# A change to a kernel

A Trainium2 kernel in raw Bass. Each change is traced through the code before it is run; then its result is given, and at the end why.

## The inputs

The reference program's inputs, by name, type and shape:

~~~text
x: float32 [256, 1024]
src: int32 [8192]
dst: int32 [8192]
L0_gnn_W_hh: float32 [2048, 1024]
L0_gnn_b_hh: float32 [1024]
L0_gnn_W_oo: float32 [2048, 1024]
L0_gnn_b_oo: float32 [1024]
L0_gnn_W_ho: float32 [2048, 1024]
L0_gnn_b_ho: float32 [1024]
L0_gnn_W_a: float32 [1024, 1]
L0_gnn_b_a: float32 [1]
L0_gnn_W_hn: float32 [2048, 1024]
L0_gnn_b_hn: float32 [1024]
L0_gnn_W_on: float32 [2048, 1024]
L0_gnn_b_on: float32 [1024]
L0_ffn_hasher_w: float32 [32, 1024]
L0_ffn_keys: float32 [256, 32]
L0_ffn_values_down: float32 [256, 1024, 32]
L0_ffn_values_up: float32 [256, 32, 1024]
L0_ffn_scale: float32 [1]
~~~

## The kernel

This version passes the check below. Parts that the changes do not touch are left out, as marked.

~~~python
from contextlib import ExitStack
import concourse.bass as bass
from concourse import mybir
from concourse.alu_op_type import AluOpType as ALU
F32 = mybir.dt.float32
F32R = mybir.dt.float32r
BF16 = mybir.dt.bfloat16
F16 = mybir.dt.float16
I32 = mybir.dt.int32
U32 = mybir.dt.uint32
ACT = mybir.ActivationFunctionType
RMAX = bass.bass_isa.ReduceOp.max
P = 128
N = 256
NT = N // P
D = 1024
C = D // P
HALF = 512
NH = 64
TURNED = 2 * N
TURNED_OWN = TURNED + P
E = 8192
ET = E // P
HEAD = 6
FIRST_TILE = [0, 1, HEAD]
JT = ET - HEAD
NBK = 16
WN = JT + NBK
COLS = HEAD + WN
IN_NF = 32
IN_RAW = 16
CHUNK = 4
REGS = 8
EARLY = 3
ROW = 80
CHUNKS = (JT + CHUNK - 1) // CHUNK
STACK_BASE = (0, 64, 128, 192)
STACK_HI = (0, 64, 0, 64)
STACK_BLOCK = (0, 1, 2, 3)
PART = 16
ACT_WINDOWS = 64
HELD = 5
POOL_TURN = {38: 25, 47: 41}
XP = 256
PD = 32
TOPK = 4
GX = 16
NG = XP // GX
UNIT = 4096
WUNITS = 20
SLOT_W = WUNITS // 2
LAST = SLOT_W + NG - 1
EPS = 1e-5
NEVER = -3.0e38
BLOCKS = GX * PD // P
def gnn_ffn(nc, x, src, dst, W_hh, b_hh, W_oo, b_oo, W_ho, b_ho, W_a, b_a, W_hn, b_hn, W_on, b_on,
            hasher_w, keys, values_down, values_up, scale, out):
    ctx = ExitStack()
    with ctx:
        def sb(name, shape, dt=F32, where=ctx):
            return where.enter_context(nc.sbuf_tensor(name, shape, dt))
        def sem(name):
            return ctx.enter_context(nc.semaphore(name))
# ... lines 64 to 69 left out
            keep = sb("keep", [P, 5, JT], F32, beneath)
        xt = sb("xt", [P, NT, D])
        wa_b = xt[:, 1, :]
        nf = sb("nf", [P, NT, D])
        nT = sb("nT", [P, C, TURNED_OWN], F32R)
        iota = sb("iota", [P, N])
        iota16 = sb("iota16", [P, N], F16)
        small = sb("small", [P, 48])
        node, block_pos, rel_neg, spare, row_no, scale_b, ba_b = (
            small[:, a:b] for a, b in ((0, 2), (2, 6), (6, 7), (7, 8), (8, 9), (9, 10), (10, 11)))
        sel_ones = small[0:5, 11:12]
        ident = sb("ident", [P, P])
        ident16 = sb("ident16", [P, P], F16)
        ones16 = sb("ones16", [P, P], F16)
        below16 = sb("below16", [P, P], F16)
        sel = sb("sel", [5, 5, P], F32R)
        with ExitStack() as beside:
# ... lines 87 to 93 left out
        ex = sb("ex", [P, COLS])
        ex_16 = sb("ex_16", [P, COLS], F16)
        ex_lo = sb("ex_lo", [P, COLS])
        idx_col = sb("idx_col", [P, 2, ET])
        slot_idx = sb("slot_idx", [P, 2, WN])
        slot_idx16 = sb("slot_idx16", [P, 2, WN], F16)
        bucket_first = sb("bucket_first", [P, NBK])
        stats = sb("stats", [P, NT, 2, 6])
        mv = sb("mv", [P, NT, 2])
        ln = sb("ln", [P, 5, NT])
        with ExitStack() as first:
            ohx = sb("ohx", [P, 2, 8, P], F32R, first)
            idx_b = sb("idx_b", [P, 2, HEAD * P], I32, first)
            chunk_row = sb("chunk_row", [P, 2, CHUNK, P], F16, first)
            chunk_col = sb("chunk_col", [P, 2, CHUNK, 2 * WN], F16, first)
        with ExitStack() as routing:
            sim = sb("sim", [P, NT, XP], F32, routing)
            rtmp = sb("rtmp", [P, 2, XP], F32, routing)
            gT_last_hi = sb("gT_last_hi", [P, BLOCKS, N], F32R, routing)
            gT_last_lo = sb("gT_last_lo", [P, BLOCKS, N], F32R, routing)
        pen = sb("pen", [P, WN, NH], BF16)
        oh_src = sb("oh_src", [P, WN, NH], F16)
        with ExitStack() as early:
            idx_rows = sb("idx_rows", [ET, 2, P], I32, early)
            idx_rowf = sb("idx_rowf", [ET, 2, P], F32, early)
            bias = sb("bias", [5, D], F32, early)
        with ExitStack() as edge:
            tab_src = sb("tab_src", [P, 4, D], F32R, edge)
            with ExitStack() as sorting:
                block2 = sb("block2", [P, 2, JT], F32, sorting)
                bucket = sb("bucket", [P, JT], F32, sorting)
                in_bucket = sb("in_bucket", [P, NBK, JT], F16, sorting)
                count16 = sb("count16", [JT, NBK], F16, sorting)
                earlier = sb("earlier", [JT, NBK, JT], F16, sorting)
                total = sb("total", [P, NBK], F32, sorting)
                total_i = sb("total_i", [P, NBK], I32, sorting)
                windows = sb("windows", [P, 3, NBK], F32, sorting)
                place = sb("place", [P, NBK, JT], F32, sorting)
                slot = sb("slot", [P, JT], F32, sorting)
                slot_i = sb("slot_i", [P, 3, JT], I32, sorting)
            tab_dst = sb("tab_dst", [P, 4, D], F32R, edge)
            with ExitStack() as looped:
                node_tail = sb("node_tail", [P, WN - IN_NF - IN_RAW, P], BF16, looped)
            chunk_gap = sb("chunk_gap", [P, CHUNK, WN], F16, edge)
            part_idx = sb("part_idx", [P, 2, WN], F16, edge)
            head_gap = sb("head_gap", [P, 4, P], F16, edge)
        fold = nf[:, 0, :]
        node_first = nf[:].rearrange("p t n -> p (t n)").bitcast(BF16).rearrange("p (w e) -> p w e", e=P)
        node_last = raw[:, 1, 0:D].bitcast(BF16).rearrange("p (w e) -> p w e", e=P)
        def node_hot(w, count=1):
            kept, at = ((node_first, w) if w < IN_NF else (node_tail, w - IN_NF) if w < WN - IN_RAW
                        else (node_last, w - (WN - IN_RAW)))
            some = kept[:, at:at + count, :]
            return some[:, 0, :] if count == 1 else some
        pen_head = segall
        gap = segall[:].bitcast(F16)
        ex_hi = logit
        win_block = (ex, ex_lo)
        same = peak[:, 0:NH].bitcast(F16).rearrange("p (s n) -> p s n", s=2)
        win_row = win_rows[64:65, :, :]
        head_pick = ohx[:, 1, 0:4, :].rearrange("p a e -> p (a e)")
# ... lines 155 to 192 left out
        ps = ctx.enter_context(nc.psum_tensor("ps", [P, 8 * HALF], F32))
        def bank(b, n=1):
            return ps[:, b * HALF:(b + n) * HALF]
        def pairs_hl(b):
            return bank(4 + b)[0:NH, :].rearrange("p (k a n) -> p k a n", k=4, a=2)
# ... lines 198 to 232 left out
        headdst_pool = sem("headdst_pool")
# ... lines 234 to 242 left out
        permuted = sem("permuted")
# ... lines 244 to 311 left out
        def pair_of(i):
            return (2, 0, 1, 2, 0, 2)[i]
        def rows(w, half, quarter):
            v = w[half * D:(half + 1) * D, :].rearrange("(c p) n -> p c n", c=C)
            return v[:, 4 * quarter:4 * quarter + 4, :]
# ... lines 317 to 322 left out
        def half(t, s, j, down=False):
            flat = t[:, s, j * UNIT // 2:(j + 1) * UNIT // 2]
            if not down:
                return flat
            if t is raw:
                return t[:, s, :].rearrange("p (n c w) -> p c n w", n=GX, c=C)[:, 4 * j:4 * j + 4, :, :]
            return flat.rearrange("p (c n w) -> p c n w", c=4, n=GX)
        def rows_hi(aT, c, t):
            return aT[:, c, NH:NH + P] if t == 0 else aT[:, c, N:N + P]
        def rows_lo(aT, c, t):
            if t:
                return aT[:, c, N + P:N + 2 * P]
            return aT[:, c, 2 * N:2 * N + P]
        def all_lo_first(aT, cs=slice(0, C)):
            return aT[:, cs, 0:N].rearrange("p c (a n) -> p c a n", n=NH)[:, :, 0:4:3, :]
        def halves(cn):
            return cn.rearrange("p c (a n) -> p c a n", n=NH)
        def table_pieces(h, t):
            return (slice(0, HALF), slice(HALF, D)) if h and t else (slice(0, D),)
        def pieces_before(k, h, t, n):
            return 10 * (k - 1) + 4 * h + 2 * (t + n)
# ... lines 344 to 394 left out
        def _(pool):
            made = [0]
            def constant(ins):
                made[0] += 1
                ins.then_inc(consts, 1)
                pool.wait_ge(consts, made[0])
            nc.gpsimd.memset(ident[:], 0.0).then_inc(pool_chain, 1)
            nc.gpsimd.memset(sel_ones[:], 1.0).then_inc(pool_chain, 1)
            pool.wait_ge(pool_chain, 2)
            constant(nc.gpsimd.affine_select(out=ident[:], in_=ident[:], compare_op=ALU.not_equal, fill=1.0,
                                             base=0, pattern=[[-1, P]], channel_multiplier=1))
# ... lines 406 to 417 left out
            for b in range(4):
                for part in (0, NH):
                    constant(nc.gpsimd.iota(block_pos[part:part + NH, b:b + 1], pattern=[[0, 1]], base=b * NH,
                                            channel_multiplier=1, allow_small_or_imprecise_dtypes=True))
            for part in (0, NH):
                constant(nc.gpsimd.iota(rel_neg[part:part + NH, :], pattern=[[0, 1]], base=-1,
                                        channel_multiplier=-1, allow_small_or_imprecise_dtypes=True))
            constant(nc.gpsimd.tensor_copy(ident16[:], ident[:]))
            constant(nc.gpsimd.memset(ones16[:], 1.0))
            constant(nc.gpsimd.affine_select(out=below16[:], in_=ones16[:], compare_op=ALU.is_gt, fill=0.0,
                                             base=0, pattern=[[1, P]], channel_multiplier=-1))
            pool.wait_ge(first_batch, 32)
            for a in range(2):
                for j, number in enumerate((row_no[:, 0:1], node[:, 1:2])):
                    last = nc.gpsimd.tensor_scalar(head_pick[:, j * N + a * P:j * N + (a + 1) * P], idx_b[:, a, 0:P],
                                                   number, None, ALU.is_equal)
            last.then_inc(picker_ready, 1)
            for a, ends in enumerate((src, dst)):
                pool.dma_start(idx_b[:, a, P:HEAD * P], ends[P:HEAD * P].partition_broadcast(P))\
                    .then_inc(batch_loaded, 16)
            def head_destinations(i):
                for b in range(4):
                    last = nc.gpsimd.tensor_scalar(ohx[:, i % 2, 4 + b, :], idx_b[:, 1, i * P:(i + 1) * P],
                                                   block_pos[:, b:b + 1], None, ALU.is_equal)
                last.then_inc(headdst_pool, 1)
            pool.wait_ge(turned_lo, 1)
            nc.gpsimd.tensor_copy(all_lo_first(nT), halves(nT[:, :, 2 * N:2 * N + P].bitcast(F32))).then_inc(both_ready, 1)
            pool.wait_ge(batch_loaded, 32)
            head_destinations(1)
            head_destinations(2)
            pool.wait_ge(sorted_ready, 1)
            for n in range(CHUNKS):
                if n >= 2:
                    pool.wait_ge(permuted, n - 1)
                for j in range(CHUNK * n, min(CHUNK * n + CHUNK, JT)):
                    last = nc.gpsimd.tensor_scalar(chunk_col[:, n % 2, j % CHUNK, 0:WN], iota16[:, 0:WN], keep[:, 2, j:j + 1],
                                                   keep[:, 0, j:j + 1], ALU.is_equal, ALU.mult)
                last.then_inc(srccol_ready, 1)
            pool.wait_ge(decoded, 1)
            pool.wait_ge(gathered, HEAD)
            for w in range(WN):
                nc.gpsimd.tensor_scalar(same[:, w % 2, :], iota16[:, 1:NH + 1], slot_idx[:, 1, w:w + 1], None,
                                        ALU.is_equal).then_inc(win_same, 1)
                nc.gpsimd.tensor_scalar(oh_src[:, w, :], iota16[:, 1:NH + 1], slot_idx[:, 0, w:w + 1], None,
                                        ALU.is_equal).then_inc(win_src, 1)
                pool.wait_ge(win_same, w + 1)
                nc.gpsimd.tensor_scalar(pen[:, w, :], same[:, w % 2, :], 1.0, -NEVER,
                                        ALU.subtract, ALU.mult).then_inc(win_pen, 1)
                if w in POOL_TURN:
                    j = sorted(POOL_TURN).index(w)
                    pool.wait_ge(hi_ready[1], 12 + j + 1)
                    pool.wait_ge(dot_done, HEAD + POOL_TURN[w] + 1)
                    nc.gpsimd.tensor_tensor(half(wlo, 1, j), half(raw, 1, j), half(whi, 1, j).bitcast(F32),
                                            ALU.subtract).then_inc(lo_ready[1], 1)
            pool.wait_ge(seg_done, COLS)
            nc.gpsimd.memset(ones[:], 1.0).then_inc(pool_chain, 1)
            for i in range(HEAD):
                nc.gpsimd.tensor_scalar(head_src[:, i, :], iota16[:], idx_col[:, 0, i:i + 1], None,
                                        ALU.is_equal).then_inc(headsrc_ready, 1)
            pool.wait_ge(hi_ready[0], 15)
            nc.gpsimd.tensor_tensor(half(wlo, 0, 0), half(raw, 0, 0), half(whi, 0, 0).bitcast(F32), ALU.subtract)\
                .then_inc(lo_ready[0], 1)
            pool.wait_ge(blocks_peaked, 1)
            pool.wait_ge(x_again, 16 * NT)
            for t in range(NT):
                nc.gpsimd.tensor_scalar(nf[:, t, :], xt[:, t, :], mv[:, t, 0:1], ln[:, 4, t:t + 1],
                                        ALU.subtract, ALU.mult).then_inc(nf_again, 1)
            for j in range(2):
                pool.wait_ge(hi_ready[0], 2 * SLOT_W + (j + 1))
                nc.gpsimd.tensor_tensor(half(wlo, 0, j, True), half(raw, 0, j, True),
                                        half(whi, 0, j, True).bitcast(F32), ALU.subtract).then_inc(lo_ready[0], 1)
        @block.scalar
        def _(act):
# ... lines 491 to 493 left out
            act.dma_start(idx_rows[:, 1, :], dst.rearrange("(t p) -> t p", p=P)).then_inc(idx_loaded, 16)
            def root(k, first, last):
                act.wait_ge(var_ready, k)
                nc.scalar.activation(ln[:, 1, first:last], ln[:, 0, first:last], ACT.Sqrt).then_inc(root_ready, 1)
            def turn_hi(k, t):
                act.wait_ge(turned, NT * k + t + 1)
                to = (NH, N)[t] if k == 0 else t * P
                nc.scalar.activation(nT[:, :, to:to + P], turned_cn[k][t], ACT.Copy).then_inc(turned_hi, 1)
            def hi(s, n, first=False, down=False, parts=(0, 1)):
                for j in parts:
                    act.wait_ge(loaded_late[s] if j and n < SLOT_W else loaded[s], 16 * n + 16)
                    if not first:
                        act.wait_ge(used[s], 2 * n + (j - 1))
                    nc.scalar.activation(half(whi, s, j, down), half(raw, s, j, down), ACT.Copy)\
                        .then_inc(hi_ready[s], 1)
            root(1, 0, NT)
            for t in range(NT):
                act.wait_ge(norm_ready, t + 1)
                nc.scalar.activation(nf_hi[:, t, :], nf[:, t, :], ACT.Copy).then_inc(nfhi_ready, 1)
            def feature_hi(h):
                act.wait_ge(feat_done, h + 1)
                nc.scalar.activation(feat_hi[:, C * h:C * h + C, :].rearrange("p c e -> p (c e)"),
                                     bank(4 + 2 * h, 2), ACT.Copy).then_inc(feathi_ready, 1)
            hi(0, 0, first=True)
            feature_hi(0)
            feature_hi(1)
            hi(1, 0, first=True)
            hi(0, 1)
            for t in range(NT):
# ... lines 523 to 527 left out
            def table_hi(k, h, tiles=range(NT)):
                for t in tiles:
                    act.wait_ge(gathered, FIRST_TILE[k])
                    if k == 1 and h == 1:
                        act.wait_ge(sorted_ready, 1)
                    for n, cols in enumerate(table_pieces(h, t)):
                        if t + n <= h:
                            act.wait_ge(table_done, 3 * (k - 1) + h + t + n + 1)
                        else:
                            act.wait_ge(used[1], 4 * k + 2 * h + 2)
                        for q in (2 * t, 2 * t + 1):
                            at = STACK_HI[q]
                            nc.scalar.activation((tab_src, tab_dst)[h][at:at + NH, STACK_BLOCK[q], cols],
                                                 bank(4 * h + 2 * t, 2)[at:at + NH, cols], ACT.Copy).then_inc(tabhi_ready, 1)
            def rank_rows():
                act.wait_ge(ranked, 1)
                for k in range(2):
                    last = nc.scalar.activation(place[:, 8 * k:8 * k + 8, :].rearrange("p k j -> p (k j)"),
                                                bank(6 + k)[:, 0:8 * JT], ACT.Copy)
                nc.scalar.activation(total[:], bank(7)[:, HALF - NBK:HALF], ACT.Copy).then_inc(rank_out, 1)
            def destination_columns(n):
                act.wait_ge(sorted_ready, 1)
                if n >= 2:
                    act.wait_ge(permuted, n - 1)
                first, count = CHUNK * n, min(CHUNK, JT - CHUNK * n)
                if n:
                    act.wait_ge(dstcol_ready, n)
                for j in range(first, first + count):
                    last = nc.scalar.activation(chunk_gap[:, j % CHUNK, :], iota16[:, 0:WN], ACT.Abs,
                                                bias=keep[:, 2, j:j + 1], scale=-1.0)
                last.then_inc(far_ready, 1)
                act.wait_ge(far_ready, n + 1)
                for j in range(first, first + count):
                    last = nc.scalar.activation(chunk_col[:, n % 2, j % CHUNK, WN:2 * WN], chunk_gap[:, j % CHUNK, :],
                                                ACT.Relu, bias=keep[:, 1, j:j + 1], scale=keep[:, 4, j:j + 1])
                last.then_inc(dstcol_ready, 1)
            def late_destinations(i):
                act.wait_ge(gathered, i - 1)
                if i > 3:
                    act.wait_ge(headdst_act, i - 3)
                for b in range(4):
                    last = nc.scalar.activation(head_gap[:, b, :], idx_b[:, 1, i * P:(i + 1) * P], ACT.Abs,
                                                bias=block_pos[:, b:b + 1], scale=-1.0)
                last.then_inc(headgap_ready, 1)
                act.wait_ge(headgap_ready, i - 2)
                nc.scalar.activation(ohx[:, i % 2, 4:8, :], head_gap[:], ACT.Relu, bias=1.0, scale=-1.0)\
                    .then_inc(headdst_act, 1)
            act.wait_ge(batch_loaded, 32)
            hi(1, 2)
            hi(0, 3, parts=(0,))
            rank_rows()
            hi(0, 3, parts=(1,))
            destination_columns(0)
            destination_columns(1)
            table_hi(1, 0)
            hi(1, 3)
            hi(0, 4, parts=(0,))
            destination_columns(2)
            hi(0, 4, parts=(1,))
            table_hi(1, 1)
            destination_columns(3)
            late_destinations(3)
            destination_columns(4)
            late_destinations(4)
            destination_columns(5)
            late_destinations(5)
            destination_columns(6)
            destination_columns(7)
            destination_columns(8)
            hi(1, 4, parts=(0,))
            destination_columns(9)
            hi(1, 4, parts=(1,))
            destination_columns(10)
            destination_columns(11)
            hi(0, 5, parts=(0,))
            destination_columns(12)
            hi(0, 5, parts=(1,))
            destination_columns(13)
            destination_columns(14)
            table_hi(2, 0)
            hi(1, 5)
            hi(0, 6)
            def window_columns(i):
                act.wait_ge(bcast_done, i + 1)
                if i:
                    act.wait_ge(onehot_ready, i)
                    act.wait_ge(hot_kept, i)
                else:
                    act.wait_ge(seg_done, HEAD)
                nc.scalar.activation(gap, bank(i % 2), ACT.Abs, bias=rel_neg[:, 0:1]).then_inc(gap_ready, 1)
# ... lines 618 to 641 left out
            nc.scalar.activation(ex_16[:], ex[:], ACT.Copy).then_inc(ex_ready, 1)
            def window_destinations(first, end):
                for w in range(first, end):
                    nc.scalar.activation(oh_dst[:, w, 0, :], pen[:, w, :], ACT.Relu,
                                         bias=ex_hi[:, HEAD + w:HEAD + w + 1]).then_inc(oh_act, 1)
# ... lines 647 to 687 left out
            def silu(g):
                act.wait_ge(used[1], 2 * g + 2 * SLOT_W)
                nc.scalar.activation(act_g[:].rearrange("p t n -> p (t n)"), d_cols, ACT.Silu)\
                    .then_inc(silu_ready, 1)
            def gT_hi_part(g, to=gT_hi):
                act.wait_ge(gT_done, g + 1)
                nc.scalar.activation(to[:].rearrange("p b n -> p (b n)"), t_cols, ACT.Copy)\
                    .then_inc(gThi_ready, 1)
# ... lines 696 to 706 left out
        def _(dve):
            links = [0]
            def link(ins):
                links[0] += 1
                ins.then_inc(chain, 1)
                dve.wait_ge(chain, links[0])
            def lo(s, n, down=False, parts=(0, 1)):
                for j in parts:
                    dve.wait_ge(hi_ready[s], 2 * n + (j + 1))
                    nc.vector.tensor_tensor(half(wlo, s, j, down), half(raw, s, j, down),
                                            half(whi, s, j, down).bitcast(F32), ALU.subtract)\
                        .then_inc(lo_ready[s], 1)
# ... lines 719 to 744 left out
            def turn_lo(k, t):
                dve.wait_ge(turned_hi, NT * k + t + 1)
                whole = turned_cn[k][t]
                at, to = ((NH, 2 * N), (N, N + P))[t] if k == 0 else (t * P, N + t * P)
                nc.vector.tensor_tensor(nT[:, :, to:to + P], whole, nT[:, :, at:at + P].bitcast(F32),
                                        ALU.subtract).then_inc(turned_lo, 1)
# ... lines 751 to 755 left out
            def feature_lo(h):
                dve.wait_ge(feathi_ready, h + 1)
                both = slice(C * h, C * h + C)
                nc.vector.tensor_tensor(feat_lo[:, both, :].rearrange("p c e -> p (c e)"), bank(4 + 2 * h, 2),
                                        feat_hi[:, both, :].rearrange("p c e -> p (c e)").bitcast(F32),
                                        ALU.subtract).then_inc(featlo_ready, 1)
# ... lines 762 to 766 left out
            def head_onehot(i):
                dve.wait_ge(batch_loaded, 32)
                if i >= 3:
                    dve.wait_ge(gathered, i - 1)
                for b in range(4):
                    last = nc.vector.tensor_scalar(ohx[:, i % 2, b, :], idx_b[:, 0, i * P:(i + 1) * P],
                                                   block_pos[:, b:b + 1], None, ALU.is_equal)
                last.then_inc(head_ready, 1)
# ... lines 775 to 789 left out
            def bucket_counts():
                dve.wait_ge(counted, 1)
                link(nc.vector.tensor_copy(count16[:], bank(7)[0:JT, HALF - 2 * NBK:HALF - NBK]))
                nc.vector.tensor_tensor(earlier[:], count16[:].unsqueeze(2).to_broadcast([JT, NBK, JT]),
                                        below16[0:JT, 0:JT].unsqueeze(1).to_broadcast([JT, NBK, JT]), ALU.mult)\
                    .then_inc(counts_ready, 1)
            def places():
# ... lines 797 to 814 left out
                link(nc.vector.tensor_scalar(slot_i[:, 2, :], slot_i[:, 0, :], P - 1, None, ALU.bitwise_and))
                nc.vector.tensor_copy(keep[:, 2:4, :], slot_i[:, 1:3, :]).then_inc(sorted_ready, 1)
            def window_rows():
                numbers = iota[:, 0:WN]
                kind, block = (t[:, 0:WN] for t in win_block)
                for o, ks in ((block, (4, 8, 12)), (kind, range(1, NBK))):
                    for k in ks:
                        first = bucket_first[:, k:k + 1]
                        if k == ks[0]:
                            link(nc.vector.tensor_scalar(o, numbers, first, None, ALU.is_ge))
                        else:
                            link(nc.vector.scalar_tensor_tensor(out=o, in0=numbers, scalar=first, in1=o,
                                                                op0=ALU.is_ge, op1=ALU.add))
                link(nc.vector.scalar_tensor_tensor(out=kind, in0=block, scalar=-4.0, in1=kind, op0=ALU.mult, op1=ALU.add))
                kind, block = (t[64:65, 0:WN] for t in win_block)
                nc.vector.tensor_scalar(win_row[:, 0, 0:WN], kind, float(D), None, ALU.mult)
                nc.vector.tensor_scalar(win_row[:, 1, 0:WN], block, float(D), None, ALU.mult)
                link(nc.vector.tensor_scalar(win_row[:, 2, 0:WN], block, float(NH), None, ALU.mult))
                nc.vector.scalar_tensor_tensor(out=win_row[:, 3, 0:WN], in0=kind, scalar=float(N),
                                               in1=win_row[:, 2, 0:WN], op0=ALU.mult, op1=ALU.add).then_inc(pair_column, 1)
                dve.wait_ge(pair_column, 1)
                nc.vector.tensor_scalar(win_row[:, 3, 0:WN], win_row[:, 3, 0:WN], 2.0, None, ALU.mult).then_inc(windows_ready, 1)
            def chunk_rows(n):
                dve.wait_ge(sorted_ready, 1)
                if n >= 2:
                    dve.wait_ge(permuted, n - 1)
                for j in range(CHUNK * n, min(CHUNK * n + CHUNK, JT)):
                    last = nc.vector.tensor_scalar(chunk_row[:, n % 2, j % CHUNK, :], iota16[:, 0:P], keep[:, 3, j:j + 1],
                                                   None, ALU.is_equal)
                last.then_inc(row_ready, 1)
            def decode():
                dve.wait_ge(permuted, CHUNKS)
                values = bank(6)[:, 0:2 * WN].rearrange("p (a w) -> p a w", a=2)
                nc.vector.tensor_tensor(slot_idx16[:], values, part_idx[:], ALU.add)
                nc.vector.tensor_tensor(slot_idx[:], values, part_idx[:], ALU.add).then_inc(decoded, 1)
            def decode_early():
                dve.wait_ge(permuted, EARLY)
                nc.vector.tensor_copy(part_idx[:].rearrange("p a w -> p (a w)"), bank(3)[:, 0:2 * WN]).then_inc(part_out, 1)
            dve.wait_ge(consts, 23)
            dve.wait_ge(idx_loaded, 32)
# ... lines 855 to 865 left out
            def table_lo(k, h, tiles=range(NT)):
                tab = (tab_src, tab_dst)[h]
                for t in tiles:
                    for n, cols in enumerate(table_pieces(h, t)):
                        for q in (2 * t, 2 * t + 1):
                            at, b = STACK_HI[q], STACK_BLOCK[q]
                            dve.wait_ge(tabhi_ready, pieces_before(k, h, t, n) + q % 2 + 1)
                            nc.vector.tensor_tensor(tab[NH - at:P - at, b, cols], bank(4 * h + 2 * t, 2)[at:at + NH, cols],
                                                    tab[at:at + NH, b, cols].bitcast(F32), ALU.subtract)\
                                .then_inc(tablo_ready, 1)
            def dot(i, q):
                dve.wait_ge(gathered, i + 1)
                nc.vector.scalar_tensor_tensor(out=bank(q, 2), in0=bank(q, 2), scalar=0.0, in1=wa_b[:],
                                               op0=ALU.max, op1=ALU.mult,
                                               accum_out=logit[:, i:i + 1]).then_inc(dot_done, 1)
            def edge_tile(i, q):
                dot(i, 2 * q)
                if i:
                    dve.wait_ge(seg_done, i)
                nc.vector.tensor_scalar(pen_head[:], iota[:], idx_col[:, 1, i:i + 1], NEVER,
                                        ALU.not_equal, ALU.mult).then_inc(pen_ready, 1)
                dve.wait_ge(pen_ready, i + 1)
                dve.wait_ge(dot_done, i + 1)
                nc.vector.scalar_tensor_tensor(out=segmax[:], in0=pen_head[:], scalar=logit[:, i:i + 1],
                                               in1=segmax[:], op0=ALU.add, op1=ALU.max).then_inc(seg_done, 1)
# ... lines 891 to 898 left out
            lo(0, 3, parts=(1,))
            chunk_rows(0)
            chunk_rows(1)
            table_lo(1, 0)
            lo(1, 3)
            head_onehot(1)
            head_onehot(2)
            chunk_rows(2)
            table_lo(1, 1, (0,))
            chunk_rows(3)
            table_lo(1, 1, (1,))
            decode_early()
            lo(0, 4, parts=(0,))
            chunk_rows(4)
            head_onehot(3)
            lo(0, 4, parts=(1,))
            for i in range(1, HEAD):
                edge_tile(i, pair_of(i))
                if 3 < i + 3 < HEAD:
                    head_onehot(i + 3)
                chunk_rows(i + 4)
            lo(1, 4, parts=(0,))
            chunk_rows(10)
            lo(1, 4, parts=(1,))
            chunk_rows(11)
            lo(0, 5, parts=(0,))
            chunk_rows(12)
            lo(0, 5, parts=(1,))
            chunk_rows(13)
            chunk_rows(14)
            decode()
            table_lo(2, 0)
            lo(1, 5)
            window_rows()
            lo(0, 6)
            table_lo(2, 1)
            def block_columns(g):
                some = slice(g * REGS, min((g + 1) * REGS, WN))
                return nc.values_load_multi_w_load_instructions(
                    win_row[0:1, 2, some], engines=[dve.engine], min_val=0, max_val=3 * NH,
                    skip_runtime_bounds_check_because="three comparisons with 0 or 1 as result, times 64")[1]
            def window_peak(w, at):
                dve.wait_ge(win_pen, w + 1)
                dve.wait_ge(dot_done, HEAD + w + 1)
                dve.wait_ge(seg_done, HEAD + w)
                some = segmax[:, bass.ds(at, NH)]
                nc.vector.scalar_tensor_tensor(out=some, in0=pen[:, w, :], scalar=logit[:, HEAD + w:HEAD + w + 1],
                                               in1=some, op0=ALU.add, op1=ALU.max).then_inc(seg_done, 1)
            dve.wait_ge(windows_ready, 1)
# ... lines 948 to 1007 left out
            def head_destination(i):
                for part, e in enumerate((ex_hi, ex_lo)):
                    last = nc.vector.tensor_scalar(head_dst[:, i, :, part, :], iota16[:].rearrange("p (k n) -> p k n", k=4),
                                                   idx_col[:, 1, i:i + 1], e[:, i:i + 1], ALU.is_equal, ALU.mult)
                last.then_inc(headdst_ready, 1)
            def window_destinations(n):
                first, end = n * PART, min((n + 1) * PART, WN)
                for part, e in ((0, ex_hi), (1, ex_lo)):
                    at = first if part else max(first, ACT_WINDOWS)
                    if at < end:
                        last = nc.vector.scalar_tensor_tensor(
                            out=oh_dst[:, at:end, part, :], in0=pen[:, at:end, :], scalar=0.0,
                            in1=e[:, HEAD + at:HEAD + end].unsqueeze(2).to_broadcast([P, end - at, NH]),
                            op0=ALU.is_equal, op1=ALU.mult)
                last.then_inc(oh_ready, 1)
# ... lines 1023 to 1107 left out
            def weigh(g):
                dve.wait_ge(silu_ready, g + 1)
                for t in range(NT):
                    w = route[:, t, bass.ds(g * GX, GX)].unsqueeze(2).to_broadcast([P, GX, PD])
                    last = nc.vector.tensor_tensor(gw[:, t, :].rearrange("p (n w) -> p n w", n=GX),
                                                   act_g[:, t, :].rearrange("p (n w) -> p n w", n=GX), w, ALU.mult)
                last.then_inc(gw_ready, 1)
            def gT_lo_part(g, to=gT_lo, part_hi=gT_hi):
                dve.wait_ge(gThi_ready, g + 1)
                nc.vector.tensor_tensor(to[:].rearrange("p b n -> p (b n)"), bank(6, 2),
                                        part_hi[:].rearrange("p b n -> p (b n)").bitcast(F32), ALU.subtract)\
                    .then_inc(gTlo_ready, 1)
# ... lines 1120 to 1130 left out
            for t in range(NT):
                nc.vector.tensor_tensor(xt[:, t, :], xt[:, t, :], nf[:, t, :], ALU.add).then_inc(x3_ready, 1)
            dve.wait_ge(x3_ready, NT)
            for n in range(2 * NT):
# ... lines 1135 to 1139 left out
        def _(pe):
            def transpose(o, i):
                k = i.shape[0]
                return nc.tensor.transpose(o, i, ident[0:k, 0:k])
            def turn(k, t):
                pe.wait_ge(norm_ready, k * NT + t + 1)
                for c in range(C):
                    last = transpose(turned_cn[k][t][:, c, :],
                                     nf[:, t, c * P:(c + 1) * P] if k == 0 else
                                     nf[:, t, :].rearrange("p (q c) -> p c q", c=C)[:, c, :])
                last.then_inc(turned, 1)
# ... lines 1151 to 1166 left out
            def three(o, a_hi, a_lo, b_hi, b_lo, start, stop):
                nc.tensor.matmul(o, a_hi, b_hi, start=start, stop=False)
                nc.tensor.matmul(o, a_lo, b_hi, start=False, stop=False)
                return nc.tensor.matmul(o, a_hi, b_lo, start=False, stop=stop)
            def add_bias(o, rows, g, start=True, stop=False):
                cols = slice(g * HALF, (g + 1) * HALF)
                nc.tensor.matmul(o, rows, bias_hi[:, cols], start=start, stop=False)
                return nc.tensor.matmul(o, rows, bias_lo[:, cols], start=False, stop=stop)
            w_hi = [whi[:, s, :].rearrange("p (c n) -> p c n", c=4) for s in range(2)]
            w_lo = [wlo[:, s, :].rearrange("p (c n) -> p c n", c=4) for s in range(2)]
            def window_values(k, g, most):
                some = slice(g * REGS, min((g + 1) * REGS, WN))
                return nc.values_load_multi_w_load_instructions(
                    win_row[0:1, k, some], engines=[pe.engine], min_val=0, max_val=most,
                    skip_runtime_bounds_check_because="a count of 0 to 3 of comparisons, times a constant")[1]
            def gather(q, hot, a, b, first=False):
                for h in range(2):
                    if first and h:
                        pe.wait_ge(tablo_ready, 20)
                    nc.tensor.matmul(bank(q + h), hot[:, 0, :], src_rows[:, bass.ds(a + h * HALF, HALF)],
                                     start=True, stop=False)
                    last = nc.tensor.matmul(bank(q + h), hot[:, 1, :], dst_rows[:, bass.ds(b + h * HALF, HALF)],
                                            start=False, stop=True)
                last.then_inc(gathered, 1)
            def gather_head(i):
                q, oh = 2 * pair_of(i), ohx[:, i % 2, :, :]
                for side, tab in enumerate((tab_src, tab_dst)):
                    for n, b in enumerate(STACK_BLOCK):
                        for h in range(2):
                            if i == 1:
                                pe.wait_ge(tablo_ready, 4 * side + n + 1 + (2 * h if side and n > 1 else 0))
                            last = nc.tensor.matmul(bank(q + h), oh[:, 4 * side + b, :],
                                                    tab[:, b, h * HALF:(h + 1) * HALF],
                                                    start=side == 0 and n == 0, stop=side == 1 and n == 3)
                last.then_inc(gathered, 1)
            def count_buckets():
                pe.wait_ge(bucket_ready, 1)
                for k in range(NBK):
                    last = nc.tensor.matmul(bank(7)[0:JT, HALF - 2 * NBK + k:HALF - 2 * NBK + k + 1],
                                            in_bucket[:, k, :], ones16[:, 0:1], start=True, stop=True)
                last.then_inc(counted, 1)
            def rank_edges():
                pe.wait_ge(counts_ready, 1)
                nc.tensor.matmul(bank(7)[:, HALF - NBK:HALF], ones16[0:JT, :], count16[:], start=True, stop=True)
                for k in range(2):
                    some = slice(8 * k, 8 * k + 8)
                    o = bank(6 + k)[:, 0:8 * JT]
                    nc.tensor.matmul(o, below16[:], in_bucket[:, some, :].rearrange("p k j -> p (k j)"),
                                     start=True, stop=False)
                    last = nc.tensor.matmul(o, ones16[0:JT, :], earlier[:, some, :].rearrange("p k j -> p (k j)"),
                                            start=False, stop=True)
                last.then_inc(ranked, 1)
            def permute(n):
                pe.wait_ge(row_ready, n + 1)
                pe.wait_ge(srccol_ready, n + 1)
                pe.wait_ge(dstcol_ready, n + 1)
                for j in range(CHUNK * n, min(CHUNK * n + CHUNK, JT)):
                    last = nc.tensor.matmul(bank(3 if n < EARLY else 6)[:, 0:2 * WN], chunk_row[:, n % 2, j % CHUNK, :],
                                            chunk_col[:, n % 2, j % CHUNK, :], start=j in (0, EARLY * CHUNK),
                                            stop=j in (EARLY * CHUNK - 1, JT - 1))
                last.then_inc(permuted, 1)
            def spread(i):
                if i >= 2:
                    pe.wait_ge(gap_ready, i - 1)
                for n in range(4):
                    w, a = 2 * i + n // 2, n % 2
                    last = nc.tensor.matmul(bank(i % 2)[:, n * P:(n + 1) * P],
                                            slot_idx16[:, a, w:w + 1].to_broadcast([P, P]), ident16[:],
                                            start=True, stop=True)
                last.then_inc(bcast_done, 1)
            def between(k, h, c):
# ... lines 1238 to 1241 left out
                if k == 1 and h == 1 and c == 3:
                    pe.wait_ge(tablo_ready, 4)
                    permute(0)
                if k == 2 and h == 0 and EARLY + HEAD - 1 + c < CHUNKS:
                    permute(EARLY + HEAD - 1 + c)
                if k == 2 and h == 1 and c == C // 2 - 1:
                    pe.wait_ge(tablo_ready, 14)
# ... lines 1249 to 1256 left out
                def add(c, t, gs=range(2)):
                    s, cc = c // 4, c % 4
                    for g in gs:
                        last = three(bank(4 * h + 2 * t + g), rows_hi(nT, c, t), rows_lo(nT, c, t),
                                     w_hi[s][:, cc, g * HALF:(g + 1) * HALF],
                                     w_lo[s][:, cc, g * HALF:(g + 1) * HALF],
                                     start=h == 0 and c == 0, stop=c == C - 1)
                    return last
                def ready(c):
                    if c % 2 == 0:
                        pe.wait_ge(lo_ready[c // 4], 2 * (2 * k + h) + (c % 4) // 2 + 1)
# ... lines 1268 to 1325 left out
            for i in range(1, HEAD):
# ... lines 1327 to 1333 left out
                if i >= 4:
                    pe.wait_ge(dot_done, 2 if i == 4 else 4)
                gather_head(i)
                permute(EARLY - 1 + i)
# ... lines 1338 to 1357 left out
            def node_bias(first_bank, k, rows=P, start=True):
                for g in range(2):
                    add_bias(bank(first_bank + g)[0:rows, :], sel[:, k, 0:rows], g, start=start)
            def unit_ready(u, j):
                pe.wait_ge(lo_ready[u % 2], 2 * (u // 2) + j + 1)
# ... lines 1363 to 1376 left out
            def last_tile(aT, u, stop=False, parts=(0, 1), consume=False):
                s = u % 2
                for j in parts:
                    unit_ready(u, j)
                    for c in (4 * s + 2 * j, 4 * s + 2 * j + 1):
                        for g in range(2):
                            last = three(bank(2 + g), rows_hi(aT, c, 1), rows_lo(aT, c, 1),
                                         w_hi[s][:, c % 4, g * HALF:(g + 1) * HALF],
                                         w_lo[s][:, c % 4, g * HALF:(g + 1) * HALF],
                                         start=False, stop=stop and c == C - 1)
                    if consume:
                        last.then_inc(used[s], 1)
# ... lines 1389 to 1410 left out
            def pair_head(i):
                pe.wait_ge(headsrc_ready, i + 1)
                pe.wait_ge(headdst_ready, i + 1)
                for b in range(4):
                    last = nc.tensor.matmul(pairs_hl(b), head_src[:, i, b * NH:(b + 1) * NH],
                                            head_dst[:, i, :, :, :],
                                            start=i == 0, stop=i == HEAD - 1)
                return last
            def own_group(u, j, k):
                s, c, g = u % 2, 4 * (u % 2) + 2 * j + k // 2, k % 2
                if k == 0:
                    unit_ready(u, j)
                three(bank(2 + g), rows_hi(nT, c, 1), rows_lo(nT, c, 1), w_hi[s][:, c % 4, g * HALF:(g + 1) * HALF],
                      w_lo[s][:, c % 4, g * HALF:(g + 1) * HALF], start=False, stop=False)
            def pair_windows(n):
                pe.wait_ge(oh_ready, n * REGS // PART + 1)
                pe.wait_ge(oh_act, min((n + 1) * REGS, ACT_WINDOWS))
                columns = window_values(3, n, 6 * N + 6 * NH)
                for w in range(n * REGS, min((n + 1) * REGS, WN)):
                    nc.tensor.matmul(bank(4, 4)[0:NH, bass.ds(columns[w % REGS], 2 * NH)], oh_src[:, w, :],
                                     oh_dst[:, w, :, :], start=False, stop=False)
# ... lines 1432 to 1470 left out
            def down_part(s, c, t):
                return three(bank(4 + t), nT[:, c, t_hi[t]], nT[:, c, t_lo[t]],
                             down_hi[s][:, c, :], down_lo[s][:, c, :], start=c == 0, stop=c == C - 1)
            def down(g, within=None, second=None):
                for c in range(C):
                    if c % 4 == 0:
                        pe.wait_ge(lo_ready[1], 2 * g + (2 * (SLOT_W - 1) + c // 4 + 1))
                    if within and c == C - 2:
                        within()
                    for t in range(NT):
                        if second and (c, t) == (0, 1):
                            second()
                        last = down_part(1, c, t)
                    if c % 4 == 3:
                        last.then_inc(used[1], 1)
            def turn_group(g):
                pe.wait_ge(gw_ready, g + 1)
                for b in range(BLOCKS):
                    for t in range(NT):
                        last = transpose(ps[:, 6 * HALF + b * N + t * P:6 * HALF + b * N + (t + 1) * P],
                                         gw[:, t, b * P:(b + 1) * P])
                last.then_inc(gT_done, 1)
            def up_block(s, b, t, h, aT_hi, aT_lo, start=False, stop=False):
                return three(bank(2 * t + h), aT_hi[:, b, t * P:(t + 1) * P], aT_lo[:, b, t * P:(t + 1) * P],
                             w_hi[s][:, b, h * HALF:(h + 1) * HALF], w_lo[s][:, b, h * HALF:(h + 1) * HALF],
                             start=start, stop=stop)
            def up(g, part, first=False):
                pe.wait_ge(lo_ready[0], 2 * g + (2 * (SLOT_W + 1) + part + 1))
                for b in (2 * part, 2 * part + 1):
                    for t in range(NT):
                        for h in range(2):
                            last = up_block(0, b, t, h, gT_hi, gT_lo, start=first and b == 0)
                last.then_inc(used[0], 1)
# ... lines 1504 to 1570 left out
_INS = ['x', 'src', 'dst', 'L0_gnn_W_hh', 'L0_gnn_b_hh', 'L0_gnn_W_oo', 'L0_gnn_b_oo', 'L0_gnn_W_ho', 'L0_gnn_b_ho',
        'L0_gnn_W_a', 'L0_gnn_b_a', 'L0_gnn_W_hn', 'L0_gnn_b_hn', 'L0_gnn_W_on', 'L0_gnn_b_on', 'L0_ffn_hasher_w',
        'L0_ffn_keys', 'L0_ffn_values_down', 'L0_ffn_values_up', 'L0_ffn_scale']
def kernel(**inputs):
# ... lines 1575 to 1580 left out
    for name in _INS:
        a = _np.ascontiguousarray(inputs[name])
        arrays[f"in_{name}_dram"] = a
        args.append(nc.dram_tensor(f"in_{name}_dram", a.shape, _mybir.dt.from_np(a.dtype), kind="ExternalInput").ap())
    out = nc.dram_tensor("out_0_dram", (N, D), _mybir.dt.float32, kind="ExternalOutput").ap()
# ... lines 1586 to 1589 left out
~~~

## The check

Each version is built for the chip and then run in the instruction-level simulator with its race detector on. The run must end, and the outputs must be finite and agree with the reference within bounds. A version can fail by a data race, a semaphore race, a deadlock, NaN or inf, wrong values, a read of memory that it has not written, or a refusal by the build. The simulator fills memory that was never written with NaN and refuses most reads of bytes that still belong to an earlier tile.

## Change 1, to the kernel above

~~~diff
--- before.py
+++ after.py
@@ -32,6 +32,8 @@
 CHUNK = 4
 REGS = 8
 EARLY = 3
+ROW_SETS = 4
+COL_SETS = 6
 ROW = 80
 CHUNKS = (JT + CHUNK - 1) // CHUNK
 STACK_BASE = (0, 64, 128, 192)
@@ -104,8 +106,7 @@
         with ExitStack() as first:
             ohx = sb("ohx", [P, 2, 8, P], F32R, first)
             idx_b = sb("idx_b", [P, 2, HEAD * P], I32, first)
-            chunk_row = sb("chunk_row", [P, 2, CHUNK, P], F16, first)
-            chunk_col = sb("chunk_col", [P, 2, CHUNK, 2 * WN], F16, first)
+            chunk_row = sb("chunk_row", [P, ROW_SETS, CHUNK, P], F16, first)
         with ExitStack() as routing:
             sim = sb("sim", [P, NT, XP], F32, routing)
             rtmp = sb("rtmp", [P, 2, XP], F32, routing)
@@ -138,6 +139,8 @@
             part_idx = sb("part_idx", [P, 2, WN], F16, edge)
             head_gap = sb("head_gap", [P, 4, P], F16, edge)
         fold = nf[:, 0, :]
+        chunk_col = nf[:].rearrange("p t n -> p (t n)").bitcast(F16)[:, 0:COL_SETS * CHUNK * 2 * WN]\
+            .rearrange("p (s j n) -> p s j n", s=COL_SETS, j=CHUNK)
         node_first = nf[:].rearrange("p t n -> p (t n)").bitcast(BF16).rearrange("p (w e) -> p w e", e=P)
         node_last = raw[:, 1, 0:D].bitcast(BF16).rearrange("p (w e) -> p w e", e=P)
         def node_hot(w, count=1):
@@ -447,10 +450,10 @@
             head_destinations(2)
             pool.wait_ge(sorted_ready, 1)
             for n in range(CHUNKS):
-                if n >= 2:
-                    pool.wait_ge(permuted, n - 1)
+                if n >= COL_SETS:
+                    pool.wait_ge(permuted, n - COL_SETS + 1)
                 for j in range(CHUNK * n, min(CHUNK * n + CHUNK, JT)):
-                    last = nc.gpsimd.tensor_scalar(chunk_col[:, n % 2, j % CHUNK, 0:WN], iota16[:, 0:WN], keep[:, 2, j:j + 1],
+                    last = nc.gpsimd.tensor_scalar(chunk_col[:, n % COL_SETS, j % CHUNK, 0:WN], iota16[:, 0:WN], keep[:, 2, j:j + 1],
                                                    keep[:, 0, j:j + 1], ALU.is_equal, ALU.mult)
                 last.then_inc(srccol_ready, 1)
             pool.wait_ge(decoded, 1)
@@ -547,8 +550,8 @@
                 nc.scalar.activation(total[:], bank(7)[:, HALF - NBK:HALF], ACT.Copy).then_inc(rank_out, 1)
             def destination_columns(n):
                 act.wait_ge(sorted_ready, 1)
-                if n >= 2:
-                    act.wait_ge(permuted, n - 1)
+                if n >= COL_SETS:
+                    act.wait_ge(permuted, n - COL_SETS + 1)
                 first, count = CHUNK * n, min(CHUNK, JT - CHUNK * n)
                 if n:
                     act.wait_ge(dstcol_ready, n)
@@ -558,7 +561,7 @@
                 last.then_inc(far_ready, 1)
                 act.wait_ge(far_ready, n + 1)
                 for j in range(first, first + count):
-                    last = nc.scalar.activation(chunk_col[:, n % 2, j % CHUNK, WN:2 * WN], chunk_gap[:, j % CHUNK, :],
+                    last = nc.scalar.activation(chunk_col[:, n % COL_SETS, j % CHUNK, WN:2 * WN], chunk_gap[:, j % CHUNK, :],
                                                 ACT.Relu, bias=keep[:, 1, j:j + 1], scale=keep[:, 4, j:j + 1])
                 last.then_inc(dstcol_ready, 1)
             def late_destinations(i):
@@ -583,9 +586,9 @@
             hi(1, 3)
             hi(0, 4, parts=(0,))
             destination_columns(2)
+            destination_columns(3)
             hi(0, 4, parts=(1,))
             table_hi(1, 1)
-            destination_columns(3)
             late_destinations(3)
             destination_columns(4)
             late_destinations(4)
@@ -836,10 +839,10 @@
                 nc.vector.tensor_scalar(win_row[:, 3, 0:WN], win_row[:, 3, 0:WN], 2.0, None, ALU.mult).then_inc(windows_ready, 1)
             def chunk_rows(n):
                 dve.wait_ge(sorted_ready, 1)
-                if n >= 2:
-                    dve.wait_ge(permuted, n - 1)
+                if n >= ROW_SETS:
+                    dve.wait_ge(permuted, n - ROW_SETS + 1)
                 for j in range(CHUNK * n, min(CHUNK * n + CHUNK, JT)):
-                    last = nc.vector.tensor_scalar(chunk_row[:, n % 2, j % CHUNK, :], iota16[:, 0:P], keep[:, 3, j:j + 1],
+                    last = nc.vector.tensor_scalar(chunk_row[:, n % ROW_SETS, j % CHUNK, :], iota16[:, 0:P], keep[:, 3, j:j + 1],
                                                    None, ALU.is_equal)
                 last.then_inc(row_ready, 1)
             def decode():
@@ -917,15 +920,14 @@
                 if 3 < i + 3 < HEAD:
                     head_onehot(i + 3)
                 chunk_rows(i + 4)
+            chunk_rows(10)
+            chunk_rows(11)
             lo(1, 4, parts=(0,))
-            chunk_rows(10)
+            chunk_rows(12)
             lo(1, 4, parts=(1,))
-            chunk_rows(11)
-            lo(0, 5, parts=(0,))
-            chunk_rows(12)
-            lo(0, 5, parts=(1,))
             chunk_rows(13)
             chunk_rows(14)
+            lo(0, 5)
             decode()
             table_lo(2, 0)
             lo(1, 5)
@@ -1221,8 +1223,8 @@
                 pe.wait_ge(srccol_ready, n + 1)
                 pe.wait_ge(dstcol_ready, n + 1)
                 for j in range(CHUNK * n, min(CHUNK * n + CHUNK, JT)):
-                    last = nc.tensor.matmul(bank(3 if n < EARLY else 6)[:, 0:2 * WN], chunk_row[:, n % 2, j % CHUNK, :],
-                                            chunk_col[:, n % 2, j % CHUNK, :], start=j in (0, EARLY * CHUNK),
+                    last = nc.tensor.matmul(bank(3 if n < EARLY else 6)[:, 0:2 * WN], chunk_row[:, n % ROW_SETS, j % CHUNK, :],
+                                            chunk_col[:, n % COL_SETS, j % CHUNK, :], start=j in (0, EARLY * CHUNK),
                                             stop=j in (EARLY * CHUNK - 1, JT - 1))
                 last.then_inc(permuted, 1)
             def spread(i):
~~~

### Trace

1. The hunks, in order.
 - Constants: `ROW_SETS = 4`, `COL_SETS = 6`.
 - `chunk_row` grows from 2 to 4 sets in scope `first`, and the separate `chunk_col` tensor goes.
 - `chunk_col` becomes an F16 view of `nf`, 6 sets.
 - Pool source columns: waits on `permuted`, set index `n % COL_SETS`.
 - ACT `destination_columns`: the same two edits.
 - ACT order: `destination_columns(3)` moves ahead of `hi(0, 4, parts=(1,))` and `table_hi(1, 1)`.
 - DVE `chunk_rows`: waits, and index `n % ROW_SETS`.
 - DVE order: `chunk_rows(10)` and `(11)` precede `lo(1, 4, ...)`; 12, 13 and 14 precede `lo(0, 5)`.
 - PE `permute`: both set indices.

2. Shapes. JT = 64 - 6 = 58, WN = 58 + 16 = 74, CHUNKS = 15. `nf` has 2 * 1024 * 4 = 8192 bytes per partition, which is 4096 F16 elements. The view takes 6 * 4 * 148 = 3552 elements, inside 4096. The bitcast and rearrange follow the same pattern as `node_first`, and the slice is contiguous, so splitting it into (s, j, n) is legal. One set is 592 elements, 1184 bytes. Every operand stays in SBUF with unit step and the same F16 dtype, on 128 partitions. Matmul operands are F16 by F16. Closed.

3. Space. Old `first`: `ohx` 8192 + `idx_b` 6144 + `chunk_row` 2048 + `chunk_col` 2368 = 18752 bytes. New: 8192 + 6144 + 4096 = 18432. The following tenants of that stack position, `pen` and `oh_src`, take 9472 each, 18944 in all, so `early` and later tensors start no lower than before. Nothing grows.

4. Does the wider `chunk_row`, bytes 14336 to 18432 of that region, meet a new alias? `oh_src` covers 9472 to 18944 and is written by Pool after `pool.wait_ge(decoded, 1)`; `decode` waits `permuted` for CHUNKS, so every permute has read its rows. The old tensors lay under the same bytes. `pen` covers 0 to 9472, which is `ohx` and part of `idx_b`, guarded by `pool.wait_ge(gathered, HEAD)` as before. The routing tensors take 12288 bytes there and do not reach `chunk_row`. Closed.

5. Row ring. `chunk_rows(n)` for n >= 4 waits `permuted` >= n - 3, and permute(n - 4) is increment number n - 3. n = 4 waits 1 and overwrites set 0, read by permute(0). n = 9 waits 6, overwriting set 1, read by permute(5). n = 14 waits 11, overwriting set 2, read by permute(10). Sets 0 to 3 are new for n = 0 to 3. Last chunk: j = 56, 57 only, both on the writer and on the reader. Exact.

6. Column ring. n = 6 waits 1 and overwrites set 0, read by permute(0); n = 10 waits 5; n = 14 waits 9 and overwrites set 2, read by permute(8). Pool and ACT use the same expression and write disjoint halves, 0:74 and 74:148. `permute` waits `row_ready`, `srccol_ready` and `dstcol_ready` at n + 1, and all 148 columns are written before they are read. Only PE increments `permuted`, so thresholds are met by one order of increments. Closed.

7. `chunk_gap` stays one set of four. `destination_columns(3)` waits `dstcol_ready` >= 3 before it overwrites the gap, and `far_ready` >= 4 before it reads. The moved call therefore still follows the reading of its predecessor's gap. Closed.

8. Is `nf` still in use when the chunks are written? Both writers wait `sorted_ready` >= 1, raised at the end of `places` on DVE. Earlier readers in print: ACT's `nf_hi` copies and PE's `turn(0, t)`. The ACT copies stand before `rank_rows` on ACT, a strict FIFO by the Trainium skill's ScalarE queue rule, and the sort goes through `rank_out`, though its wait lies in the part-hidden `places`. The PE transposes feed `turned`, then `turned_hi`, then `turned_lo`; `rank_edges` raises `ranked` from a later matmul if issued after them, and the skill's TensorE page states that matmuls complete in program order. The call site of `rank_edges` is left out. Its placement is indicated by ACT, which runs `rank_rows()` after `feature_hi` and `hi(1, 2)`, inside the first projection, and that projection needs both tiles turned. No printed reader of `nf` remains beyond this.

9. Later users of `nf`. `node_first` takes all of `nf` for window one-hots. Those come from `bcast_done`, raised by `spread`, which reads `slot_idx16`, written by `decode` after `permuted` reaches 15. So permutes have finished reading before the one-hots are stored. The later Pool rewrite of `nf` waits `blocks_peaked`. `fold = nf[:, 0, :]` is used only in lines left out; `node_first` holding the same bytes makes a use during the window stage impossible, but a use between the sort and the windows cannot be excluded by print. It stays a small residual.

10. Deadlock on DVE. `chunk_rows(10)` needs 7 permutes and `(11)` needs 8, now before `lo(1, 4, parts=(0,))`. permute(7) follows `gather_head(5)`, which `edge_tile(5)` has already awaited; it needs row set 7 (written at i = 3) and dstcol 8, from `destination_columns(7)`, ahead of `hi(1, 4)` on ACT. The old `chunk_rows(9)` awaited the same 8 at that point. Closed.

11. `chunk_rows(12)` needs 9, so permute(8) in `between` for k = 2, h = 0, c = 0. Its stage waits `lo_ready[0]` >= 9, met by `lo(0, 4, parts=(0,))`. `chunk_rows(13)` needs permute(9) at c = 1. `chunk_rows(14)` needs permute(10) at c = 2, with `lo_ready[0]` >= 10 at most, met by `lo(0, 4, parts=(1,))`. dstcol for permute(8), (9) and (10) comes from `destination_columns(8)`, `(9)` and `(10)`, ahead of `hi(0, 5)`. None waits on `lo(0, 5)`. In `between`, lines are left out; of the printed ones, the `permute` calls for k = 2, h = 0 depend on the moved calls.

12. Deadlock on ACT. `hi(0, 5, parts=(0,))` waits `used[0]` >= 9, the first half of the k = 2, h = 0 unit, then `hi(0, 5, parts=(1,))` waits 10, reached by c = 3. Those need permutes to 8 and 10, whose rows are written before `lo(0, 5)` and whose columns come from `destination_columns(8)` to `(10)`, ahead of each `hi`. `destination_columns(3)` moved earlier has no wait on `permuted`, so it cannot hold `hi(0, 4, parts=(1,))` back. No cycle.

13. PSUM: permute(0) to (2) still use bank 3 and the rest bank 6, starting at j = 0 and 12. permute(3) follows `gather_head(1)`, whose waits reach `tablo_ready` 10, so the table reads of bank 6 are over. Unchanged order.

14. Weighing: the rings are exact, the order has no cycle, space shrinks. The riskiest new access is the first chunk write into `nf`, closed on its printed side by `pool.wait_ge(sorted_ready, 1)` and `act.wait_ge(sorted_ready, 1)`, and at the far end by `dve.wait_ge(permuted, CHUNKS)` in `decode`. The residual is a hidden reader of `nf` or `fold`, which would be a race. The forecast is a pass.

Verdict before the run: it passes the check (chance of passing: 86 in 100).

### Result

The version passed the check. It also gave the right result on a Trainium2 chip.

## Why change 1 passed

A near version failed with a data race:

~~~text
RaceCondition: Single-core race (core 0)
WRITE(oh_src) without proper synchronization with prior op READ(idx_b) which is Pool instruction #41, but this WRITE is only synchronized with Pool instructions through #34.
Prior Instruction I-260 :  PL TensorScalarPtr out=[dt.float32r@ohx_set+1920:[[2048, 128], [1, 128]]] in=[dt.int32@idx_b_set+896:[[1536, 128], [1, 128]], dt.float32@small_set+5:[[48, 128], [1, 1]]] op0=AluOpType.is_equal reverse0=False op1=AluOpType.bypass reverse1=False apply_transpose=False is_tensor_scalar_addr=False is_scalar_tensor_tensor=False is_tensor_tensor_scan=False negate_second_output=False  update:S[headdst_pool]++1
[cut]
~~~

From that version to this one (the hunks that bear on the fault; 4 others are left out):

~~~diff
--- before.py
+++ after.py
@@ -106,4 +107,5 @@
             ohx = sb("ohx", [P, 2, 8, P], F32R, first)
             idx_b = sb("idx_b", [P, 2, HEAD * P], I32, first)
+            chunk_row = sb("chunk_row", [P, ROW_SETS, CHUNK, P], F16, first)
         with ExitStack() as routing:
             sim = sb("sim", [P, NT, XP], F32, routing)
@@ -113,8 +115,4 @@
         pen = sb("pen", [P, WN, NH], BF16)
         oh_src = sb("oh_src", [P, WN, NH], F16)
-        chunk_row = pen[:].rearrange("p w n -> p (w n)")[:, 0:DEPTH * CHUNK * P].bitcast(F16)\
-            .rearrange("p (s j n) -> p s j n", s=DEPTH, j=CHUNK)
-        chunk_col = oh_src[:].rearrange("p w n -> p (w n)")[:, 0:DEPTH * CHUNK * 2 * WN]\
-            .rearrange("p (s j n) -> p s j n", s=DEPTH, j=CHUNK)
         with ExitStack() as early:
             idx_rows = sb("idx_rows", [ET, 2, P], I32, early)
@@ -142,4 +140,6 @@
             head_gap = sb("head_gap", [P, 4, P], F16, edge)
         fold = nf[:, 0, :]
+        chunk_col = nf[:].rearrange("p t n -> p (t n)").bitcast(F16)[:, 0:COL_SETS * CHUNK * 2 * WN]\
+            .rearrange("p (s j n) -> p s j n", s=COL_SETS, j=CHUNK)
         node_first = nf[:].rearrange("p t n -> p (t n)").bitcast(BF16).rearrange("p (w e) -> p w e", e=P)
         node_last = raw[:, 1, 0:D].bitcast(BF16).rearrange("p (w e) -> p w e", e=P)
@@ -451,8 +451,8 @@
             pool.wait_ge(sorted_ready, 1)
             for n in range(CHUNKS):
-                if n >= DEPTH:
-                    pool.wait_ge(permuted, n - DEPTH + 1)
+                if n >= COL_SETS:
+                    pool.wait_ge(permuted, n - COL_SETS + 1)
                 for j in range(CHUNK * n, min(CHUNK * n + CHUNK, JT)):
-                    last = nc.gpsimd.tensor_scalar(chunk_col[:, n % DEPTH, j % CHUNK, 0:WN], iota16[:, 0:WN], keep[:, 2, j:j + 1],
+                    last = nc.gpsimd.tensor_scalar(chunk_col[:, n % COL_SETS, j % CHUNK, 0:WN], iota16[:, 0:WN], keep[:, 2, j:j + 1],
                                                    keep[:, 0, j:j + 1], ALU.is_equal, ALU.mult)
                 last.then_inc(srccol_ready, 1)
@@ -562,5 +562,5 @@
                 act.wait_ge(far_ready, n + 1)
                 for j in range(first, first + count):
-                    last = nc.scalar.activation(chunk_col[:, n % DEPTH, j % CHUNK, WN:2 * WN], chunk_gap[:, j % CHUNK, :],
+                    last = nc.scalar.activation(chunk_col[:, n % COL_SETS, j % CHUNK, WN:2 * WN], chunk_gap[:, j % CHUNK, :],
                                                 ACT.Relu, bias=keep[:, 1, j:j + 1], scale=keep[:, 4, j:j + 1])
                 last.then_inc(dstcol_ready, 1)
~~~

The easiest break is which bytes the chunk sets borrow. By stack order, `idx_b` spans bytes 8192 to 14336 of its region and `oh_src` later starts at byte 9472.

The near version laid `chunk_col` over `oh_src`, and for their first sets the chunk writers' only wait on another engine is `sorted_ready`. The message's Pool read is `head_destinations(1)`, b = 3: `idx_b` elements 896 to 1023, bytes 11776 to 12288. That meets chunk sets 1 and 2 there. The message says the write is synchronized with Pool only through #34, while the read is #41. The writing instruction is cut; it may be ACT's `destination_columns(1)` or Pool's own write of chunk 2's source columns, since `sorted_ready` orders neither after Pool's head destinations.

Here `chunk_col` is a view of `nf`, and `chunk_row` has its own bytes, 14336 to 18432, past `idx_b`. The real `oh_src` writes come after `pool.wait_ge(decoded, 1)` and `pool.wait_ge(gathered, HEAD)`. Reuse inside the rings is held by `permuted, n - COL_SETS + 1` and `permuted, n - ROW_SETS + 1`; `node_first` takes the `nf` bytes only after `decode` has waited for CHUNKS permutes. The deciding rule, that an overlapping write needs a synchronized path from the earlier read, is from the message.

The trace in hindsight. Steps 4, 6, 8 and 9 decided it: byte ranges of the borrowed memory, the column ring, and the earlier and later users of `nf`. Recounted: 18432 bytes in scope `first`, 3552 of 4096 elements in the view, ring waits 1, 5 and 9, DVE waits 7, 8, 9, 10 and 11. 

Step 4 did not spell out that `oh_src` overlaps `idx_b` too, the pair the near version raced on; its `gathered, HEAD` guard covers that pair as well. Steps 8 and 9 rested on left-out lines: the `rank_edges` call site, `places`, the wait that holds `spread` behind `decode`, and any use of `fold`. The simulator pass settles, for its race detector, that no hidden reader of `nf` races in this version. The right chip result is reported separately.

To carry over. When a staging buffer is moved onto another tensor's bytes, list every tensor that shares those bytes and check that the buffer's first write waits for the last access of each earlier one, not only for the data it consumes, and that each later one's first write waits for the buffer's last reader.
